# Reordered start-up of a fused two-layer graph kernel: weight loads and preparation, bias rows, and the early pieces of groups 0 and 1

A Trainium2 kernel in Tile, reviewed for correctness before it was run.

## The reference

~~~python
import numpy as np
import jax
import jax.numpy as jnp
def _softmax(x, axis=-1):
    return jax.nn.softmax(x, axis=axis)
def _gelu(x):
    return jax.nn.gelu(x, approximate=True)
def _silu(x):
    return jax.nn.silu(x)
def _sigmoid(x):
    return jax.nn.sigmoid(x)
def _layernorm(x, axis=-1, eps=1e-5):
    m = jnp.mean(x, axis=axis, keepdims=True)
    v = jnp.var(x, axis=axis, keepdims=True)
    return (x - m) / jnp.sqrt(v + eps)
def _scatter_add(tgt, idx, src, axis=0):
    return tgt.at[idx].add(src)
def _segment_sum(src, seg, n):
    return jax.ops.segment_sum(src, seg, n)
kernel_name = 'mk_adj_preln_d2_adj_64_eb52b3'
def setup_inputs(seed: int = 0):
    np.random.seed(seed)
    _w = jnp.asarray
    def _rec_inputs():
        import jax
        import jax.numpy as jnp
        _gk = jax.random.key(seed)
        x = -0.006082 + 1.001 * jax.random.normal(jax.random.fold_in(_gk, 1), (128, 128, 64), jnp.float32)
        _a = jax.random.bernoulli(jax.random.fold_in(_gk, 2), 0.0625, (128, 128, 128))
        _a = jnp.logical_or(_a, jnp.swapaxes(_a, -1, -2))
        _a = jnp.logical_or(_a, jnp.eye(128, dtype=bool))
        _af = _a.astype(jnp.float32)
        _af = _af * jax.random.uniform(jax.random.fold_in(_gk, 3), (128, 128, 128), jnp.float32, 0.05, 4.42607)
        adj = _af
        return x, adj
    x, adj = _rec_inputs()
    def _L0_gnn_setup():
        import jax, jax.numpy as jnp
        import numpy as np
        key = jax.random.key(seed)
        ks = jax.random.split(key, 6)
        B, N, F, H, O = (2, 512, 64, 192, 64)
        x = jax.random.normal(ks[0], (B, N, F), dtype=jnp.float32)
        adj = jax.random.normal(ks[1], (B, N, N), dtype=jnp.float32)
        W1 = jax.random.normal(ks[2], (2 * F, H), dtype=jnp.float32) * (1.0 / np.sqrt(2 * F))
        b1 = jax.random.normal(ks[3], (H,), dtype=jnp.float32) * 0.02
        W2 = jax.random.normal(ks[4], (H, O), dtype=jnp.float32) * (1.0 / np.sqrt(H))
        b2 = jax.random.normal(ks[5], (O,), dtype=jnp.float32) * 0.02
        return {'x': x, 'adj': adj, 'W1': W1, 'b1': b1, 'W2': W2, 'b2': b2}
    _L0_gnn_all = _L0_gnn_setup()
    _L0_gnn_in = {k: v for k, v in _L0_gnn_all.items() if k in ('W1', 'b1', 'W2', 'b2', )}
    del _L0_gnn_all
    def _L1_gnn_setup():
        import jax, jax.numpy as jnp
        import numpy as np
        B, N, F_IN, F_OUT = (32, 2048, 64, 64)
        key = jax.random.key(seed)
        k1, k2, k3 = jax.random.split(key, 3)
        vertices = jax.random.normal(k1, (B, N, F_IN), dtype=jnp.float32)
        g_mat = jax.random.uniform(k2, (B, N, N), dtype=jnp.float32)
        W = jax.random.normal(k3, (F_OUT, F_IN), dtype=jnp.float32) * (1.0 / np.sqrt(F_IN))
        return {'vertices': vertices, 'g_mat': g_mat, 'W': W}
    _L1_gnn_all = _L1_gnn_setup()
    _L1_gnn_in = {k: v for k, v in _L1_gnn_all.items() if k in ('W', )}
    del _L1_gnn_all
    return {
        "x": x,
        "adj": adj,
        "L0_gnn_W1": _L0_gnn_in["W1"],
        "L0_gnn_b1": _L0_gnn_in["b1"],
        "L0_gnn_W2": _L0_gnn_in["W2"],
        "L0_gnn_b2": _L0_gnn_in["b2"],
        "L1_gnn_W": _L1_gnn_in["W"],
    }
def reference(x, adj, L0_gnn_W1, L0_gnn_b1, L0_gnn_W2, L0_gnn_b2, L1_gnn_W):
    import jax
    import jax.numpy as jnp
    def _L0_gnn_ref(x, adj, W1, b1, W2, b2):
        import jax, jax.numpy as jnp
        import numpy as np
        F = x.shape[-1]
        mask = (adj > 0.0).astype(x.dtype)
        W1a, W1b = (W1[:F], W1[F:])
        xj_proj = x @ W1a
        diff = x[:, :, None, :] - x[:, None, :, :]
        h = jax.nn.relu(xj_proj[:, :, None, :] + diff @ W1b + b1)
        hm = jnp.einsum('bjkh,bjk->bjh', h, mask)
        deg = jnp.sum(mask, axis=-1)
        return hm @ W2 + deg[..., None] * b2
    def _L1_gnn_ref(vertices, g_mat, W):
        import jax, jax.numpy as jnp
        import numpy as np
        B, N, F_IN, F_OUT = (32, 2048, 64, 64)
        agg = jnp.einsum('bnm,bmf->bnf', g_mat, vertices)
        out = jnp.einsum('bnf,of->bno', agg, W)
        return out
    h = jnp.maximum(_layernorm(x, axis=-1), 0.0)
    x = x + _L0_gnn_ref(h, adj, L0_gnn_W1, L0_gnn_b1, L0_gnn_W2, L0_gnn_b2)
    h = jnp.maximum(_layernorm(x, axis=-1), 0.0)
    x = x + _L1_gnn_ref(h, adj, L1_gnn_W)
    return x
_drawn_inputs = setup_inputs
def setup_inputs(seed=0):
    import zlib
    import numpy as np
    out = dict(_drawn_inputs(seed))
    spreads = {}
    factors = {}
    for name, (base, spread) in spreads.items():
        noise = np.random.default_rng([zlib.crc32(name.encode()), seed]).standard_normal(out[name].shape)
        drawn = base * np.exp(spread * noise) if base else spread * noise
        out[name] = jnp.asarray(drawn.astype(out[name].dtype))
    for name, factor in factors.items():
        out[name] = (out[name] * factor).astype(out[name].dtype)
    return out
~~~

## The kernel before

This version passed the check below.

~~~python
from contextlib import ExitStack
import concourse.bass as bass
import concourse.tile as tile
from concourse import mybir
from concourse.masks import make_identity
from concourse._compat import with_exitstack
F32 = mybir.dt.float32
BF16 = mybir.dt.bfloat16
I32 = mybir.dt.int32
AF = mybir.ActivationFunctionType
ALU = mybir.AluOpType
AX = mybir.AxisListType
PSUM = bass.MemoryType.PSUM
BIG = 128.0
def dense_path(tc, x, adj, W1, b1, W2, b2, W, out):
    nc = tc.nc
    B, N, F = x.shape
    H = W1.shape[1]
    O = W2.shape[1]
    P = 128
    HC = H // 2
    NJ = 4
    EPS = 1e-5
    with ExitStack() as ctx:
        const = ctx.enter_context(tc.tile_pool(name="dconst", bufs=1))
        work = ctx.enter_context(tc.tile_pool(name="dwork", bufs=2))
        ps = ctx.enter_context(tc.tile_pool(name="dps", bufs=2, space=PSUM))
        ident = const.tile([P, P], F32, tag="dident", name="dident")
        make_identity(nc, ident)
        eps = const.tile([P, 1], F32, tag="deps", name="deps")
        nc.gpsimd.memset(eps, EPS)
        wa = const.tile([F, H], F32, tag="dwa", name="dwa")
        wb = const.tile([F, H], F32, tag="dwb", name="dwb")
        w2 = const.tile([HC, 2, O], F32, tag="dw2", name="dw2")
        b1c = const.tile([HC, 2], F32, tag="db1", name="db1")
        b2s = const.tile([P, O], F32, tag="db2", name="db2")
        wl = const.tile([O, F], F32, tag="dwl", name="dwl")
        wlt = const.tile([F, O], F32, tag="dwlt", name="dwlt")
        nc.sync.dma_start(wa, W1[0:F, :])
        nc.sync.dma_start(wb, W1[F : 2 * F, :])
        nc.sync.dma_start(w2, W2.rearrange("(c h) o -> h c o", h=HC))
        nc.sync.dma_start(b1c, b1.rearrange("(c h) -> h c", h=HC))
        nc.sync.dma_start(b2s, b2.unsqueeze(0).to_broadcast([P, O]))
        nc.sync.dma_start(wl, W)
        pw = ps.tile([F, O], F32, tag="dsm", name="dpw")
        nc.tensor.transpose(pw, wl, ident[0:O, 0:O])
        nc.vector.tensor_copy(wlt, pw)
        def norm(src, tag):
            sm = work.tile([P, 1], F32, tag="dsmm", name=f"dsm{tag}")
            nc.vector.tensor_reduce(sm, src, AX.X, ALU.add)
            mean = work.tile([P, 1], F32, tag="dmean", name=f"dmean{tag}")
            nc.vector.tensor_scalar(mean, sm, 1.0 / F, None, ALU.mult)
            xc = work.tile([P, F], F32, tag="dxc", name=f"dxc{tag}")
            nc.vector.tensor_scalar(xc, src, mean, None, ALU.subtract)
            sq = work.tile([P, F], F32, tag="dsq", name=f"dsq{tag}")
            nc.vector.tensor_tensor(sq, xc, xc, ALU.mult)
            vs = work.tile([P, 1], F32, tag="dvs", name=f"dvs{tag}")
            nc.vector.tensor_reduce(vs, sq, AX.X, ALU.add)
            sd = work.tile([P, 1], F32, tag="dsd", name=f"dsd{tag}")
            nc.scalar.activation(sd, vs, AF.Sqrt, bias=eps, scale=1.0 / F)
            rs = work.tile([P, 1], F32, tag="drs", name=f"drs{tag}")
            nc.vector.reciprocal(rs, sd)
            h = work.tile([P, F], F32, tag=f"dh{tag}", name=f"dh{tag}")
            nc.vector.tensor_scalar(h, xc, rs, 0.0, ALU.mult, ALU.max)
            return h
        with tc.For_i(0, B, 1) as b:
            xt = work.tile([P, F], F32, tag="dx", name="dx")
            nc.sync.dma_start(xt, x[bass.ds(b, 1)].rearrange("b n f -> n (b f)"))
            at = work.tile([P, N], F32, tag="dadj", name="dadj")
            nc.sync.dma_start(at, adj[bass.ds(b, 1)].rearrange("b j k -> j (b k)"))
            mask = work.tile([P, N], F32, tag="dmask", name="dmask")
            nc.vector.tensor_scalar(mask, at, 0.0, None, ALU.is_gt)
            h = norm(xt, "a")
            pt = ps.tile([P, P], F32, tag="dsm", name="dpt")
            nc.tensor.transpose(pt[0:F, :], h, ident)
            hT = work.tile([F, N], F32, tag="dhT", name="dhT")
            nc.vector.tensor_copy(hT, pt[0:F, :])
            pt2 = ps.tile([P, P], F32, tag="dsm", name="dpt2")
            nc.tensor.transpose(pt2, at, ident)
            aT = work.tile([P, N], F32, tag="daT", name="daT")
            nc.vector.tensor_copy(aT, pt2)
            mT = work.tile([P, N], F32, tag="dmT", name="dmT")
            nc.vector.tensor_scalar(mT, aT, 0.0, None, ALU.is_gt)
            Aq, Cq, hm = [], [], []
            for c in range(2):
                hs = slice(c * HC, (c + 1) * HC)
                pa = ps.tile([P, P], F32, tag="dsm", name=f"dpa{c}")
                nc.tensor.matmul(pa[0:HC, :], wa[:, hs], hT, start=True, stop=False)
                nc.tensor.matmul(pa[0:HC, :], wb[:, hs], hT, start=False, stop=True)
                a = work.tile([HC, N], F32, tag=f"dA{c}", name=f"dA{c}")
                nc.vector.tensor_scalar(a, pa[0:HC, :], b1c[:, c : c + 1], None, ALU.add)
                pc = ps.tile([P, P], F32, tag="dsm", name=f"dpc{c}")
                nc.tensor.matmul(pc[0:HC, :], wb[:, hs], hT, start=True, stop=True)
                cc = work.tile([HC, N], F32, tag=f"dC{c}", name=f"dC{c}")
                nc.vector.tensor_copy(cc, pc[0:HC, :])
                Aq.append(a)
                Cq.append(cc)
                hm.append(work.tile([HC, N], F32, tag=f"dhm{c}", name=f"dhm{c}"))
            for jb in range(N // NJ):
                mk = ps.tile([HC, NJ, N], F32, tag="dmk", name=f"dmk{jb}")
                for i in range(NJ):
                    j = jb * NJ + i
                    nc.tensor.matmul(
                        mk[:, i, :],
                        ident[:, j : j + 1].to_broadcast([P, HC]),
                        mask,
                        start=True,
                        stop=True,
                    )
                js = slice(jb * NJ, (jb + 1) * NJ)
                for c in range(2):
                    t = work.tile([HC, NJ, N], F32, tag="dt", name=f"dt{jb}_{c}")
                    nc.vector.tensor_tensor(
                        t,
                        Aq[c][:, js].unsqueeze(2).to_broadcast([HC, NJ, N]),
                        Cq[c].unsqueeze(1).to_broadcast([HC, NJ, N]),
                        ALU.subtract,
                    )
                    tf = t.rearrange("p j k -> p (j k)")
                    nc.vector.scalar_tensor_tensor(
                        tf, tf, 0.0, mk.rearrange("p j k -> p (j k)"), ALU.max, ALU.mult
                    )
                    nc.vector.tensor_reduce(hm[c][:, js], t, AX.X, ALU.add)
            py = ps.tile([P, O], F32, tag="dy", name="dpy")
            for c in range(2):
                nc.tensor.matmul(py, hm[c], w2[:, c, :], start=c == 0, stop=False)
            nc.tensor.matmul(py, mT, b2s, start=False, stop=True)
            x1 = work.tile([P, F], F32, tag="dx1", name="dx1")
            nc.vector.tensor_tensor(x1, py, xt, ALU.add)
            h2 = norm(x1, "b")
            pg = ps.tile([P, P], F32, tag="dsm", name="dpg")
            nc.tensor.matmul(pg[0:F, :], h2, aT, start=True, stop=True)
            ag = work.tile([F, N], F32, tag="dag", name="dag")
            nc.vector.tensor_copy(ag, pg[0:F, :])
            po = ps.tile([P, O], F32, tag="dy", name="dpo")
            nc.tensor.matmul(po, ag, wlt, start=True, stop=True)
            ot = work.tile([P, O], F32, tag="dot", name="dot")
            nc.vector.tensor_tensor(ot, po, x1, ALU.add)
            nc.sync.dma_start(out[bass.ds(b, 1)].rearrange("b n o -> n (b o)"), ot)
@with_exitstack
def kernel_body(
    ctx: ExitStack,
    tc: tile.TileContext,
    x: bass.AP,
    adj: bass.AP,
    W1: bass.AP,
    b1: bass.AP,
    W2: bass.AP,
    b2: bass.AP,
    W: bass.AP,
    out: bass.AP,
):
    nc = tc.nc
    def mm(*args, **kw):
        return tc.keep_in_program_order(nc.tensor.matmul(*args, **kw))
    def tp(*args, **kw):
        return tc.keep_in_program_order(nc.tensor.transpose(*args, **kw))
    B, N, F = x.shape
    H = W1.shape[1]
    O = W2.shape[1]
    P = 128
    G = 4
    NG = B // G
    D = 6
    E = 128
    Q = 4
    QN = N // Q
    JH = 64
    ND = D * JH
    C0 = 128
    C1 = H - C0
    K3 = 3 * QN
    EPS = 1e-5
    assert N == P and F == 64 and O == F and C1 == 64 and B == NG * G
    flag = ctx.enter_context(tc.tile_pool(name="flag", bufs=1))
    ovf = flag.tile([P, G], F32, tag="ovf", name="ovf")
    nc.vector.memset(ovf, 0.0)
    ovi = flag.tile([1, 1], I32, tag="ovi", name="ovi")
    with ExitStack() as main:
        const = main.enter_context(tc.tile_pool(name="const", bufs=1))
        loads = main.enter_context(tc.tile_pool(name="loads", bufs=2))
        grp = main.enter_context(tc.tile_pool(name="grp", bufs=2))
        one = main.enter_context(tc.tile_pool(name="one", bufs=1))
        tmp = main.enter_context(tc.tile_pool(name="tmp", bufs=2))
        ps_g = main.enter_context(tc.tile_pool(name="ps_g", bufs=3, space=PSUM))
        ps_m = main.enter_context(tc.tile_pool(name="ps_m", bufs=2, space=PSUM))
        def gtile(name):
            return ps_g.tile([P, 2, 512], F32, tag="g", name=name)
        def mtile(name):
            return ps_m.tile([P, 512], F32, tag="m", name=name)
        ident = const.tile([P, P], F32, tag="ident", name="ident")
        make_identity(nc, ident)
        identb = const.tile([P, P], BF16, tag="identb", name="identb")
        nc.vector.tensor_copy(identb, ident)
        id32 = const.tile([P, QN], F32, tag="id32", name="id32")
        nc.vector.tensor_reduce(
            id32, ident.rearrange("p (q j) -> p j q", q=Q), AX.X, ALU.add
        )
        id3 = const.tile([P, QN], BF16, tag="id3", name="id3")
        nc.vector.tensor_copy(id3, id32)
        eps = const.tile([P, 1], F32, tag="eps", name="eps")
        nc.gpsimd.memset(eps, EPS)
        ones = const.tile([P, P], F32, tag="ones", name="ones")
        nc.gpsimd.memset(ones, 1.0)
        oneb = const.tile([P, P], BF16, tag="oneb", name="oneb")
        nc.vector.memset(oneb, 1.0)
        moneb = const.tile([P, P], BF16, tag="moneb", name="moneb")
        nc.vector.memset(moneb, -1.0)
        upper = const.tile([P, P], F32, tag="upper", name="upper")
        nc.gpsimd.affine_select(
            upper, ones, pattern=[[1, P]], base=0, channel_multiplier=-1,
            compare_op=ALU.is_gt, fill=0.0,
        )
        upb = const.tile([P, P], BF16, tag="upb", name="upb")
        nc.vector.tensor_copy(upb, upper)
        trib = const.tile([P, P], BF16, tag="trib", name="trib")
        nc.vector.scalar_tensor_tensor(trib, ident, BIG, upper, ALU.mult, ALU.add)
        triq = const.tile([P, P], BF16, tag="triq", name="triq")
        nc.vector.memset(triq, 0.0)
        for q in range(Q):
            s = slice(q * QN, (q + 1) * QN)
            nc.vector.tensor_copy(triq[s, s], trib[s, s])
        iov = const.tile([P, E], F32, tag="iov", name="iov")
        nc.gpsimd.iota(
            iov, pattern=[[1, E]], base=0, channel_multiplier=0,
            allow_small_or_imprecise_dtypes=True,
        )
        ioe = const.tile([P, E], F32, tag="ioe", name="ioe")
        nc.vector.tensor_scalar(ioe, iov, BIG, None, ALU.add)
        wa2 = const.tile([P, H], F32, tag="wa2", name="wa2")
        wb2 = const.tile([P, H], F32, tag="wb2", name="wb2")
        w2a = const.tile([C0, O], F32, tag="w2a", name="w2a")
        w2h = const.tile([C0, O], F32, tag="w2h", name="w2h")
        w2bd = const.tile([P, 2, O], F32, tag="w2bd", name="w2bd")
        wl1 = const.tile([P, P], F32, tag="wl1", name="wl1")
        wl1t = const.tile([P, P], F32, tag="wl1t", name="wl1t")
        b2s = const.tile([P, O], F32, tag="b2s", name="b2s")
        b1c = const.tile([P, 1], F32, tag="b1c", name="b1c")
        b1d = const.tile([P, 1], F32, tag="b1d", name="b1d")
        bias = const.tile([P, H + O], F32, tag="bias", name="bias")
        nc.vector.memset(w2bd, 0.0)
        nc.vector.memset(wl1, 0.0)
        for p in range(2):
            s = slice(p * F, (p + 1) * F)
            nc.scalar.dma_start(wa2[s, :], W1[0:F, :])
            nc.scalar.dma_start(wb2[s, :], W1[F : 2 * F, :])
            nc.scalar.dma_start(w2bd[s, p, :], W2[C0:H, :])
            nc.scalar.dma_start(wl1[s, s], W)
            nc.scalar.dma_start(b1d[s, :], b1[C0:H].unsqueeze(1))
        nc.scalar.dma_start(w2a, W2[0:C0, :])
        nc.scalar.dma_start(b2s, b2.unsqueeze(0).to_broadcast([P, O]))
        nc.scalar.dma_start(bias[:, 0:H], b1.unsqueeze(0).to_broadcast([P, H]))
        nc.scalar.dma_start(b1c, b1[0:C0].unsqueeze(1))
        nc.vector.tensor_scalar(w2h, w2a, 0.5, None, ALU.mult)
        wp = const.tile([P, 2 * H + O], F32, tag="wp", name="wp")
        wab = wp[:, H : 2 * H]
        nc.vector.tensor_scalar(wp[:, 0:H], wb2, -1.0, None, ALU.mult)
        nc.vector.tensor_tensor(wab, wa2, wb2, ALU.add)
        pw = mtile("pw")
        tp(pw[:, 0:P], wab[:, 0:C0], ident)
        wT = one.tile([P, P], F32, tag="wT", name="wT")
        nc.vector.tensor_copy(wT, pw[:, 0:P])
        pc = mtile("pc")
        mm(pc[:, 0:O], wT, w2h, start=True, stop=True)
        nc.vector.tensor_copy(wp[:, 2 * H : 2 * H + O], pc[:, 0:O])
        b1x = one.tile([P, P], F32, tag="b1x", name="b1x")
        nc.vector.tensor_copy(b1x, b1c.to_broadcast([P, P]))
        pb = mtile("pb")
        mm(pb[:, 0:O], b1x, w2h, start=True, stop=True)
        nc.vector.tensor_tensor(bias[:, H : H + O], pb[:, 0:O], b2s, ALU.add)
        pl = mtile("pl")
        tp(pl[:, 0:P], wl1, ident)
        nc.vector.tensor_copy(wl1t, pl[:, 0:P])
        biasp = const.tile([P, H + O], BF16, tag="biasp", name="biasp")
        nc.vector.memset(biasp, 0.0)
        left = bias
        for i in range(3):
            pt = one.tile([P, H + O], BF16, tag=f"bp{i}", name=f"bp{i}")
            nc.vector.tensor_copy(pt, left)
            nc.vector.tensor_copy(biasp[i * 32 : i * 32 + 1, :], pt[i * 32 : i * 32 + 1, :])
            if i < 2:
                nxt = one.tile([P, H + O], F32, tag=f"br{i}", name=f"br{i}")
                nc.vector.tensor_tensor(nxt, left, pt, ALU.subtract)
                left = nxt
        groups: dict[int, dict] = {}
        def bc(t, n, axis):
            shape = list(t.shape)
            shape.insert(axis, n)
            return t.unsqueeze(axis).to_broadcast(shape)
        def norm_a(src, u):
            st = tmp.tile([P, G, 6], F32, tag="st", name=f"st{u}")
            mv = tmp.tile([P, G, 2], F32, tag="mv", name=f"mv{u}")
            for b in range(G):
                nc.vector.bn_stats(st[:, b, :], src[:, b, :])
            for b in range(G):
                nc.vector.bn_aggr(mv[:, b, :], st[:, b, :])
            return mv
        def norm_b(src, mv, to, u):
            sd = tmp.tile([P, G], F32, tag="sd", name=f"sd{u}")
            nc.scalar.activation(sd, mv[:, :, 1], AF.Sqrt, bias=eps)
            rs = tmp.tile([P, G], F32, tag="rs", name=f"rs{u}")
            nc.vector.reciprocal(rs, sd)
            mr = tmp.tile([P, G], F32, tag="mr", name=f"mr{u}")
            nc.vector.scalar_tensor_tensor(mr, mv[:, :, 0], -1.0, rs, ALU.mult, ALU.mult)
            for b in range(G):
                nc.scalar.activation(
                    to(b), src[:, b, :], AF.Relu, bias=mr[:, b : b + 1], scale=rs[:, b : b + 1]
                )
        def load(g):
            d = groups[g] = {}
            d["x"] = loads.tile([P, G, F], F32, tag="x", name=f"x{g}", bufs=3)
            nc.sync.dma_start(d["x"], x[g * G : (g + 1) * G].rearrange("b n f -> n b f"))
            d["adj"] = loads.tile([P, G, N], F32, tag="adj", name=f"adj{g}")
            nc.sync.dma_start(d["adj"], adj[g * G : (g + 1) * G].rearrange("b j k -> j b k"))
        def pre_adj(g):
            d = groups[g]
            pt = mtile(f"pt{g}")
            for b in range(G):
                tp(pt[:, b * N : (b + 1) * N], d["adj"][:, b, :], ident)
            d["adjT"] = grp.tile([P, G, N], F32, tag="adjT", name=f"adjT{g}", bufs=3)
            nc.scalar.activation(
                d["adjT"].rearrange("k b j -> k (b j)"), pt, AF.Copy
            )
            d["maskT"] = grp.tile([P, G, N], BF16, tag="maskT", name=f"maskT{g}")
            nc.vector.tensor_scalar(d["maskT"], d["adjT"], 0.0, None, ALU.is_gt)
            d["mv"] = norm_a(d["x"], f"a{g}")
        def pre_norm(g):
            d = groups[g]
            d["h"] = tmp.tile([P, 2, 2, F], F32, tag="h", name=f"h{g}")
            norm_b(d["x"], d["mv"], lambda b: d["h"][:, b % 2, b // 2, :], f"a{g}")
        def pre_rank(g):
            d = groups[g]
            pq = mtile(f"pq{g}")
            mm(
                pq, triq, d["maskT"].rearrange("k b j -> k (b j)"), start=True, stop=True
            )
            d["qs"] = grp.tile([P, G, N], BF16, tag="qs", name=f"qs{g}")
            qf = d["qs"].rearrange("k b j -> k (b j)")
            nc.scalar.activation(qf, pq, AF.Copy)
            d["ov"] = grp.tile([P, G, N], BF16, tag="ov", name=f"ov{g}")
            nc.vector.tensor_scalar(d["ov"], d["qs"], float(D) + BIG, None, ALU.is_ge)
        def pre_slots(g):
            d = groups[g]
            d["S"] = one.tile([P, D, G * N], BF16, tag="S", name=f"S{g}")
            d["S3"] = grp.tile([K3, Q, D, G * N], BF16, tag="S3", name=f"S3{g}")
            for i in range(D):
                nc.vector.tensor_scalar(
                    d["S"][:, i, :], d["qs"].rearrange("k b j -> k (b j)"),
                    float(i) + BIG, None, ALU.is_equal,
                )
            for q in range(Q):
                for part in range(3):
                    nc.sync.dma_start(
                        d["S3"][part * QN : (part + 1) * QN, q],
                        d["S"][q * QN : (q + 1) * QN],
                    )
        def pre_hT(g):
            d = groups[g]
            ph = mtile(f"ph{g}")
            for r in range(2):
                tp(
                    ph[:, r * N : (r + 1) * N],
                    d["h"][:, r].rearrange("n p f -> n (p f)"),
                    ident,
                )
            d["hT"] = tmp.tile([P, 2, N], F32, tag="hT", name=f"hT{g}")
            nc.scalar.activation(
                d["hT"].rearrange("p r n -> p (r n)"), ph[:, 0 : 2 * N], AF.Copy
            )
        def pre_count(g):
            d = groups[g]
            pd = mtile(f"pd{g}")
            for b in range(G):
                mm(
                    pd[:, b : b + 1], d["maskT"][:, b, :], oneb[:, 0:1], start=True, stop=True
                )
                mm(
                    pd[:, G + b : G + b + 1], d["ov"][:, b, :], oneb[:, 0:1], start=True, stop=True
                )
            d["dn"] = grp.tile([P, 2, G], F32, tag="dn", name=f"dn{g}")
            nc.vector.tensor_copy(d["dn"].rearrange("j t b -> j (t b)"), pd[:, 0 : 2 * G])
            d["nb"] = tmp.tile([P, G], BF16, tag="nb", name=f"nb{g}")
            nc.vector.tensor_copy(d["nb"], d["dn"][:, 1])
        def pre_pads(g):
            d = groups[g]
            pn = mtile(f"pn{g}")
            for t, w in (("maskT", oneb), ("ov", moneb)):
                mm(
                    pn, w, d[t].rearrange("k b j -> k (b j)"), start=t == "maskT", stop=t == "ov"
                )
            d["np0"] = grp.tile([P, G, N], F32, tag="np0", name=f"np0{g}", bufs=1)
            nc.scalar.activation(
                d["np0"].rearrange("p b j -> p (b j)"), pn, AF.Copy, bias=-float(Q * D)
            )
            nc.gpsimd.tensor_tensor(d["ra0"], d["ra0"], d["np0"], ALU.mult)
            for p in range(2):
                s = slice(p * C1, (p + 1) * C1)
                nc.gpsimd.tensor_tensor(
                    d["ra1"][s], d["ra1"][s], d["np0"][s, 2 * p : 2 * p + 2], ALU.mult
                )
        def pre_proj(g, r):
            d = groups[g]
            if r == 0:
                d["ca"] = grp.tile([P, 3, 2, G, H], BF16, tag="ca", name=f"ca{g}")
                d["e"] = grp.tile([P, G, O], F32, tag="e", name=f"e{g}", bufs=3)
            pp = gtile(f"pp{g}_{r}")
            for p in range(2):
                s = slice(p * F, (p + 1) * F)
                mm(
                    pp[:, p, 0 : 2 * H + O], d["hT"][s, r], wp[s, :],
                    start=True, stop=False, skip_group_check=True,
                )
            for p in range(2):
                mm(
                    pp[:, p, H : 2 * H + O], oneb, biasp,
                    start=False, stop=True, skip_group_check=True,
                )
            x = pp[:, :, 0 : 2 * H].rearrange("n p (t u) -> n p t u", t=2)
            parts = [
                d["ca"][:, i].rearrange("n t (p r) u -> n r p t u", p=2)[:, r] for i in range(3)
            ]
            nc.scalar.activation(parts[0], x, AF.Copy)
            rest = tmp.tile([P, 2, 2, H], F32, tag="rest", name=f"rest{g}_{r}")
            nc.vector.tensor_tensor(rest, x, parts[0], ALU.subtract)
            for p in range(2):
                b = 2 * p + r
                nc.vector.scalar_tensor_tensor(
                    d["e"][:, b], pp[:, p, 2 * H : 2 * H + O], d["dn"][:, 0, b : b + 1],
                    d["x"][:, b], ALU.mult, ALU.add,
                )
            nc.scalar.activation(parts[1], rest, AF.Copy)
            nc.gpsimd.tensor_tensor(parts[2], rest, parts[1], ALU.subtract)
        def pre_stack(g):
            d = groups[g]
            d["k3"] = grp.tile([K3, Q, 2, G, H], BF16, tag="k3", name=f"k3{g}")
            for q in range(Q):
                for part in range(3):
                    nc.sync.dma_start(
                        d["k3"][part * QN : (part + 1) * QN, q],
                        d["ca"][q * QN : (q + 1) * QN, part],
                    )
        def pre_ra(g):
            d = groups[g]
            d["ra0"] = grp.tile([P, G, N], F32, tag="ra0", name=f"ra0{g}")
            d["ra1"] = grp.tile([P, 2, N], F32, tag="ra1", name=f"ra1{g}")
            halves = [slice(p * F, (p + 1) * F) for p in range(2)]
            pr = gtile(f"pr{g}")
            for p, s in enumerate(halves):
                mm(
                    pr[:, p, 0 : 2 * N].rearrange("h (r n) -> h r n", r=2),
                    wab[s, 0:C0], d["hT"][s], start=True, stop=True,
                )
            for p, s in enumerate(halves):
                mm(
                    pr[s, p, 2 * N : 4 * N].rearrange("h (r n) -> h r n", r=2),
                    wab[s, C0:H], d["hT"][s], start=True, stop=True,
                )
            nc.scalar.activation(
                d["ra0"].rearrange("h (p r) n -> h p (r n)", p=2), pr[:, :, 0 : 2 * N],
                AF.Abs, bias=b1c,
            )
            for p, s in enumerate(halves):
                nc.scalar.activation(
                    d["ra1"][s].rearrange("h r n -> h (r n)"),
                    pr[s, p, 2 * N : 4 * N], AF.Relu, bias=b1d[s],
                )
        def pre_edge_a(g):
            d = groups[g]
            pv = mtile(f"pv{g}")
            mm(pv[:, 0:G], upb, d["nb"], start=True, stop=True)
            mm(pv[:, G : 2 * G], oneb, d["nb"], start=True, stop=True)
            nc.vector.tensor_tensor(ovf, ovf, pv[:, G : 2 * G], ALU.max)
            d["half"] = tmp.tile([P, G], F32, tag="half", name=f"half{g}")
            nc.vector.tensor_scalar(d["half"], d["dn"][:, 1], -0.5, 0.5, ALU.mult, ALU.add)
            mid = tmp.tile([P, G], F32, tag="mid", name=f"mid{g}")
            nc.vector.tensor_tensor(mid, d["half"], pv[:, 0:G], ALU.subtract)
            d["et"] = tmp.tile([P, G, E], F32, tag="et", name=f"et{g}", bufs=1)
            for b in range(G):
                nc.scalar.activation(d["et"][:, b, :], iov, AF.Abs, bias=mid[:, b : b + 1])
        def pre_place(g):
            d = groups[g]
            pj = mtile(f"pj{g}")
            for b in range(G):
                mm(
                    pj[:, b * N : (b + 1) * N], d["ov"][:, b, :], trib,
                    start=b == 0, stop=False, skip_group_check=True,
                )
            mm(
                pj.rearrange("j (b k) -> j b k", b=G), upb, bc(d["nb"], N, 2),
                start=False, stop=True, skip_group_check=True,
            )
            d["qj"] = tmp.tile([P, G, N], BF16, tag="qj", name=f"qj{g}", bufs=1)
            nc.scalar.activation(d["qj"].rearrange("j b k -> j (b k)"), pj, AF.Copy)
        def pre_edge_b(g):
            d = groups[g]
            for b in range(G):
                nc.scalar.activation(
                    d["et"][:, b, :], d["et"][:, b, :], AF.Relu, bias=d["half"][:, b : b + 1]
                )
            d["R"] = grp.tile([P, G, E], BF16, tag="R", name=f"R{g}")
            nc.scalar.activation(d["R"], d["et"], AF.Relu, bias=ones[:, 0:1], scale=-1.0)
        def pre_edge_c(g):
            d = groups[g]
            pr = mtile(f"prt{g}")
            for b in range(G):
                mm(
                    pr[:, b * N : (b + 1) * N], d["R"][:, b, :], identb, start=True, stop=True
                )
            d["RT"] = grp.tile([P, G, N], F32, tag="RT", name=f"RT{g}")
            nc.scalar.activation(d["RT"].rearrange("e b j -> e (b j)"), pr, AF.Copy)
        def pre_edge_d(g):
            d = groups[g]
            pg = mtile(f"pgq{g}")
            for b in range(G):
                mm(
                    pg[:, b * E : (b + 1) * E], d["qj"][:, b, :], d["R"][:, b, :],
                    start=True, stop=True,
                )
            d["S2"] = grp.tile([P, G, E], BF16, tag="S2", name=f"S2{g}")
            nc.vector.tensor_tensor(
                d["S2"], pg.rearrange("k (b e) -> k b e", b=G), bc(ioe, G, 1), ALU.is_equal
            )
        def edge_x(g, r):
            d = groups[g]
            if r == 0:
                d["X"] = grp.tile([P, G, H], F32, tag="X", name=f"X{g}", bufs=1)
            px = mtile(f"px{g}_{r}")
            for p in range(2):
                b = 2 * p + r
                for t, one_hot in enumerate(("S2", "R")):
                    for i in range(3):
                        mm(
                            px[:, p * H : (p + 1) * H], d[one_hot][:, b, :], d["ca"][:, i, t, b],
                            start=t + i == 0, stop=t + i == 3,
                        )
            pxv = px[:, 0 : 2 * H].rearrange("e (p u) -> e p u", p=2)
            nc.scalar.activation(d["X"][:, r::2, 0:C0], pxv[:, :, 0:C0], AF.Abs)
            nc.scalar.activation(d["X"][:, r::2, C0:H], pxv[:, :, C0:H], AF.Relu)
        def edge_sum(g):
            d = groups[g]
            ph = mtile(f"pe0{g}")
            for b in range(G):
                o = ph[:, b * N : (b + 1) * N]
                mm(
                    o, d["X"][:, b, 0:C0], d["RT"][:, b, :], start=True, stop=False
                )
                for i in range(3):
                    mm(
                        o, d["ca"][:, i, 0, b, 0:C0], d["maskT"][:, b, :],
                        start=False, stop=i == 2,
                    )
            d["u0"] = tmp.tile([P, G, N], F32, tag="u0", name=f"u0{g}", bufs=1)
            nc.vector.tensor_tensor(
                d["u0"], ph.rearrange("h (b j) -> h b j", b=G), d["ra0"], ALU.add
            )
        def edge_sum1(g):
            d = groups[g]
            ph = mtile(f"pe1{g}")
            for b in (0, 2, 1, 3):
                p, r = b // 2, b % 2
                mm(
                    ph[p * C1 : (p + 1) * C1, r * N : (r + 1) * N], d["X"][:, b, C0:H],
                    d["RT"][:, b, :], start=True, stop=True,
                )
            d["u1"] = tmp.tile([P, 2, N], F32, tag="u1", name=f"u1{g}", bufs=1)
            nc.vector.tensor_tensor(
                d["u1"], ph[:, 0 : 2 * N].rearrange("h (r j) -> h r j", r=2), d["ra1"], ALU.add
            )
        def post0(g):
            d = groups[g]
            py = mtile(f"py{g}")
            d["py"] = py
            for i, t in enumerate((d["u0"], d["hm0"][:, 0], d["hm0"][:, 1])):
                for p in range(2):
                    s = slice(p * O, (p + 1) * O)
                    mm(
                        py[s, 0 : 2 * N], w2h,
                        t[:, 2 * p : 2 * p + 2].rearrange("h r j -> h (r j)"),
                        start=i == 0, stop=False, skip_group_check=True,
                    )
            w = w2bd.rearrange("h p o -> h (p o)")
            for i, t in enumerate(("u1", "hm1")):
                mm(
                    py[:, 0 : 2 * N], w, d[t].rearrange("h r j -> h (r j)"),
                    start=False, stop=i == 1, skip_group_check=True,
                )
            d["ys"] = tmp.tile([P, 2, N], F32, tag="ys", name=f"ys{g}")
            nc.scalar.activation(
                d["ys"].rearrange("p r j -> p (r j)"), py[:, 0 : 2 * N], AF.Copy
            )
        def post1(g):
            d = groups[g]
            pt = mtile(f"pty{g}")
            for r in range(2):
                tp(pt[:, r * N : (r + 1) * N], d["ys"][:, r], ident)
            d["x1"] = grp.tile([P, G, F], F32, tag="x1", name=f"x1{g}")
            nc.vector.tensor_tensor(
                d["x1"].rearrange("j (p r) o -> j r p o", p=2),
                pt[:, 0 : 2 * N].rearrange("j (r p o) -> j r p o", r=2, p=2),
                d["e"].rearrange("j (p r) o -> j r p o", p=2),
                ALU.add,
            )
            d["mv"] = norm_a(d["x1"], f"b{g}")
        def post2(g):
            d = groups[g]
            d["h2"] = tmp.tile([P, G, F], F32, tag="h2", name=f"h2{g}")
            norm_b(d["x1"], d["mv"], lambda b: d["h2"][:, b, :], f"b{g}")
        def post3(g):
            d = groups[g]
            pg = mtile(f"pga{g}")
            for b in (0, 2, 1, 3):
                p, r = b // 2, b % 2
                mm(
                    pg[p * F : (p + 1) * F, r * N : (r + 1) * N], d["h2"][:, b], d["adjT"][:, b],
                    start=True, stop=True,
                )
            d["agg"] = tmp.tile([P, 2, N], F32, tag="agg", name=f"agg{g}")
            nc.scalar.activation(
                d["agg"].rearrange("p r n -> p (r n)"), pg[:, 0 : 2 * N], AF.Copy
            )
        def post4(g):
            d = groups.pop(g)
            po = mtile(f"po{g}")
            por = po[:, 0 : G * O].rearrange("j (p r o) -> j r p o", p=2, r=2)
            for r in range(2):
                mm(por[:, r], d["agg"][:, r], wl1t, start=True, stop=True)
            ot = tmp.tile([P, G, O], F32, tag="ot", name=f"ot{g}")
            nc.vector.tensor_tensor(
                ot, po[:, 0 : G * O].rearrange("j (b o) -> j b o", b=G), d["x1"], ALU.add
            )
            nc.sync.dma_start(out[g * G : (g + 1) * G].rearrange("b n o -> n b o"), ot)
        class Job:
            def __init__(self, g, kind, b, jh, qp):
                self.g, self.kind, self.b, self.jh, self.qp = g, kind, b, jh, qp
                self.gt = gtile(f"g{g}_{kind}_{b}_{jh}_{qp}")
                if kind == 0:
                    self.parts = [(b, slice(0, C0), slice(0, P))]
                else:
                    self.parts = [
                        (2 * p + b, slice(C0, H), slice(p * C1, (p + 1) * C1)) for p in range(2)
                    ]
            def cols(self, rows, i):
                return self.gt[rows, i, 0:ND].rearrange("h (d j) -> h d j", d=D)
            def fill(self):
                d = groups[self.g]
                j0 = self.jh * JH
                for i in range(2):
                    q = 2 * self.qp + i
                    for b, us, rows in self.parts:
                        mm(
                            self.cols(rows, i), d["k3"][:, q, 0, b, us],
                            d["S3"][:, q, :, b * N + j0 : b * N + j0 + JH],
                            start=True, stop=False, skip_group_check=True,
                        )
                for w in range(2):
                    for i in range(2):
                        for b, us, rows in self.parts:
                            mm(
                                self.cols(rows, i)[:, :, w * QN : (w + 1) * QN],
                                d["k3"][:, 2 * self.jh + w, 1, b, us], bc(id3[0:K3, :], D, 1),
                                start=False, stop=w == 1, skip_group_check=True,
                            )
            def drain(self):
                g, b, jh, qp = self.g, self.b, self.jh, self.qp
                d = groups[g]
                js = slice(jh * JH, (jh + 1) * JH)
                if self.kind == 0:
                    if "hm0" not in d:
                        d["hm0"] = grp.tile([P, 2, G, N], F32, tag="hm0", name=f"hm0{g}")
                    nc.vector.tensor_reduce(
                        d["hm0"][:, qp, b, js],
                        self.gt[:, :, 0:ND].rearrange("h i (d j) -> h j i d", d=D),
                        AX.XY, ALU.add, apply_absolute_value=True,
                    )
                    return
                key = f"T{b}_{jh}"
                if key not in d:
                    d[key] = tmp.tile([P, 2, 2 * D, JH], F32, tag="T", name=f"{key}_{g}", bufs=2)
                    d[key + "n"] = 0
                nc.scalar.activation(
                    d[key][:, qp].rearrange("h (i d) j -> h i d j", i=2),
                    self.gt[:, :, 0:ND].rearrange("h i (d j) -> h i d j", d=D),
                    AF.Relu,
                )
                d[key + "n"] += 1
                if d[key + "n"] == 2:
                    if "hm1" not in d:
                        d["hm1"] = grp.tile([P, 2, N], F32, tag="hm1", name=f"hm1{g}")
                    t = d[key].rearrange("h q d j -> h (q d) j")
                    n = 4 * D
                    while n > 3:
                        n //= 2
                        nc.gpsimd.tensor_tensor(t[:, 0:n], t[:, 0:n], t[:, n : 2 * n], ALU.add)
                    nc.gpsimd.tensor_tensor(t[:, 0], t[:, 0], t[:, 1], ALU.add)
                    nc.gpsimd.tensor_tensor(d["hm1"][:, b, js], t[:, 0], t[:, 2], ALU.add)
        AHEAD = {
            2: (pre_adj,),
            3: (pre_norm,),
            4: (pre_rank, pre_slots,),
            5: (pre_hT,),
            6: (pre_count,),
            8: (lambda g: pre_proj(g, 0),),
            9: (lambda g: pre_proj(g, 1), pre_stack,),
            13: (pre_edge_a,),
            14: (pre_place,),
            20: (pre_edge_b,),
            22: (pre_edge_d,),
            23: (pre_ra, pre_pads, pre_edge_c,),
        }
        OWN = {
            3: (lambda g: edge_x(g, 0),),
            5: (lambda g: edge_x(g, 1),),
            9: (edge_sum1,),
            11: (edge_sum,),
        }
        BEHIND = {
            5: (post0,),
            7: (post1,),
            18: (post2,),
            19: (post3,),
            23: (post4,),
        }
        T = 24
        def pieces(table, t, g):
            if 0 <= g < NG:
                for f in table.get(t, ()):
                    f(g)
        load(0)
        for t in range(T):
            pieces(AHEAD, t, 0)
        for g in range(NG):
            if g + 1 < NG:
                load(g + 1)
            for t in range(T):
                i, k = divmod(t, 6)
                r, jh = divmod(i, 2)
                k, qp = divmod(k, 2)
                job = Job(g, 1, r, jh, qp) if k == 2 else Job(g, 0, 2 * k + r, jh, qp)
                job.fill()
                job.drain()
                pieces(OWN, t, g)
                pieces(BEHIND, t, g - 1)
                pieces(AHEAD, t, g + 1)
        for t in range(T):
            pieces(BEHIND, t, NG - 1)
        om = one.tile([P, 1], F32, tag="om", name="om")
        nc.vector.tensor_reduce(om, ovf, AX.X, ALU.max)
        nc.vector.tensor_scalar(ovi, om[0:1, :], float(E), None, ALU.is_gt)
    over = nc.values_load(ovi[0:1, 0:1], min_val=0, max_val=1)
    with tc.If(over > 0):
        dense_path(tc, x, adj, W1, b1, W2, b2, W, out)
_INS = ["x", "adj", "L0_gnn_W1", "L0_gnn_b1", "L0_gnn_W2", "L0_gnn_b2", "L1_gnn_W"]
_OUTS = [((128, 128, 64), "float32")]
def kernel(**inputs):
    import numpy as _np
    import concourse.bacc as _bacc
    import concourse.tile as _tile
    from concourse import mybir as _mybir
    from concourse.bass_utils import run_bass_kernel_spmd as _run
    nc = _bacc.Bacc("TRN2", target_bir_lowering=False, num_devices=1)
    arrays, args = {}, []
    for name in _INS:
        a = _np.ascontiguousarray(inputs[name])
        arrays[f"in_{name}_dram"] = a
        args.append(nc.dram_tensor(f"in_{name}_dram", a.shape, _mybir.dt.from_np(a.dtype), kind="ExternalInput").ap())
    for i, (shape, dtype) in enumerate(_OUTS):
        dt = _mybir.dt.from_np(_np.dtype(dtype))
        args.append(nc.dram_tensor(f"out_{i}_dram", shape, dt, kind="ExternalOutput").ap())
    with _tile.TileContext(nc) as tc:
        kernel_body(tc, *args)
    r = _run(nc, [arrays], core_ids=[0])
    got = tuple(r.results[0][f"out_{i}_dram"] for i in range(len(_OUTS)))
    return got[0]
~~~

## The change

The change shortens the time before the first main job. Input loads go ahead of the weight loads, weight preparation is split into three steps that interleave with group 0's preparation, and a dummy Sqrt brings in the activation table early. Group 0's edge work, which the first jobs do not need, moves into the first trips of the main loop. Part of group 1's preparation moves ahead of that loop. The bias rows are now built in both 64-partition halves, so that each bias matmul contracts over 64 rows only.

~~~diff
--- before.py
+++ after.py
@@ -187,8 +187,16 @@
         def gtile(name):
             return ps_g.tile([P, 2, 512], F32, tag="g", name=name)
         def mtile(name):
             return ps_m.tile([P, 512], F32, tag="m", name=name)
+        eps = const.tile([P, 1], F32, tag="eps", name="eps")
+        nc.gpsimd.memset(eps, EPS)
+        first = const.tile([P, 1], F32, tag="first", name="first")
+        nc.scalar.activation(first, eps, AF.Sqrt)
+        w2bd = const.tile([P, 2, O], F32, tag="w2bd", name="w2bd")
+        nc.vector.memset(w2bd, 0.0)
+        wl1 = const.tile([P, P], F32, tag="wl1", name="wl1")
+        nc.vector.memset(wl1, 0.0)
         ident = const.tile([P, P], F32, tag="ident", name="ident")
         make_identity(nc, ident)
         identb = const.tile([P, P], BF16, tag="identb", name="identb")
         nc.vector.tensor_copy(identb, ident)
@@ -197,10 +205,10 @@
             id32, ident.rearrange("p (q j) -> p j q", q=Q), AX.X, ALU.add
         )
         id3 = const.tile([P, QN], BF16, tag="id3", name="id3")
         nc.vector.tensor_copy(id3, id32)
-        eps = const.tile([P, 1], F32, tag="eps", name="eps")
-        nc.gpsimd.memset(eps, EPS)
+        id64 = const.tile([P, 4], F32, tag="id64", name="id64")
+        nc.vector.tensor_tensor(id64, ident[:, 0:4], ident[:, F : F + 4], ALU.add)
         ones = const.tile([P, P], F32, tag="ones", name="ones")
         nc.gpsimd.memset(ones, 1.0)
         oneb = const.tile([P, P], BF16, tag="oneb", name="oneb")
         nc.vector.memset(oneb, 1.0)
@@ -226,63 +234,67 @@
             allow_small_or_imprecise_dtypes=True,
         )
         ioe = const.tile([P, E], F32, tag="ioe", name="ioe")
         nc.vector.tensor_scalar(ioe, iov, BIG, None, ALU.add)
-        wa2 = const.tile([P, H], F32, tag="wa2", name="wa2")
-        wb2 = const.tile([P, H], F32, tag="wb2", name="wb2")
+        w1 = const.tile([P, 2, H], F32, tag="w1", name="w1")
         w2a = const.tile([C0, O], F32, tag="w2a", name="w2a")
         w2h = const.tile([C0, O], F32, tag="w2h", name="w2h")
-        w2bd = const.tile([P, 2, O], F32, tag="w2bd", name="w2bd")
-        wl1 = const.tile([P, P], F32, tag="wl1", name="wl1")
         wl1t = const.tile([P, P], F32, tag="wl1t", name="wl1t")
         b2s = const.tile([P, O], F32, tag="b2s", name="b2s")
         b1c = const.tile([P, 1], F32, tag="b1c", name="b1c")
         b1d = const.tile([P, 1], F32, tag="b1d", name="b1d")
         bias = const.tile([P, H + O], F32, tag="bias", name="bias")
-        nc.vector.memset(w2bd, 0.0)
-        nc.vector.memset(wl1, 0.0)
-        for p in range(2):
-            s = slice(p * F, (p + 1) * F)
-            nc.scalar.dma_start(wa2[s, :], W1[0:F, :])
-            nc.scalar.dma_start(wb2[s, :], W1[F : 2 * F, :])
-            nc.scalar.dma_start(w2bd[s, p, :], W2[C0:H, :])
-            nc.scalar.dma_start(wl1[s, s], W)
-            nc.scalar.dma_start(b1d[s, :], b1[C0:H].unsqueeze(1))
-        nc.scalar.dma_start(w2a, W2[0:C0, :])
-        nc.scalar.dma_start(b2s, b2.unsqueeze(0).to_broadcast([P, O]))
-        nc.scalar.dma_start(bias[:, 0:H], b1.unsqueeze(0).to_broadcast([P, H]))
-        nc.scalar.dma_start(b1c, b1[0:C0].unsqueeze(1))
-        nc.vector.tensor_scalar(w2h, w2a, 0.5, None, ALU.mult)
         wp = const.tile([P, 2 * H + O], F32, tag="wp", name="wp")
         wab = wp[:, H : 2 * H]
-        nc.vector.tensor_scalar(wp[:, 0:H], wb2, -1.0, None, ALU.mult)
-        nc.vector.tensor_tensor(wab, wa2, wb2, ALU.add)
-        pw = mtile("pw")
-        tp(pw[:, 0:P], wab[:, 0:C0], ident)
-        wT = one.tile([P, P], F32, tag="wT", name="wT")
-        nc.vector.tensor_copy(wT, pw[:, 0:P])
-        pc = mtile("pc")
-        mm(pc[:, 0:O], wT, w2h, start=True, stop=True)
-        nc.vector.tensor_copy(wp[:, 2 * H : 2 * H + O], pc[:, 0:O])
-        b1x = one.tile([P, P], F32, tag="b1x", name="b1x")
-        nc.vector.tensor_copy(b1x, b1c.to_broadcast([P, P]))
-        pb = mtile("pb")
-        mm(pb[:, 0:O], b1x, w2h, start=True, stop=True)
-        nc.vector.tensor_tensor(bias[:, H : H + O], pb[:, 0:O], b2s, ALU.add)
-        pl = mtile("pl")
-        tp(pl[:, 0:P], wl1, ident)
-        nc.vector.tensor_copy(wl1t, pl[:, 0:P])
         biasp = const.tile([P, H + O], BF16, tag="biasp", name="biasp")
-        nc.vector.memset(biasp, 0.0)
-        left = bias
-        for i in range(3):
-            pt = one.tile([P, H + O], BF16, tag=f"bp{i}", name=f"bp{i}")
-            nc.vector.tensor_copy(pt, left)
-            nc.vector.tensor_copy(biasp[i * 32 : i * 32 + 1, :], pt[i * 32 : i * 32 + 1, :])
-            if i < 2:
-                nxt = one.tile([P, H + O], F32, tag=f"br{i}", name=f"br{i}")
-                nc.vector.tensor_tensor(nxt, left, pt, ALU.subtract)
-                left = nxt
+        def weight_loads():
+            nc.sync.dma_start(w2a, W2[0:C0, :])
+            nc.sync.dma_start(b1c, b1[0:C0].unsqueeze(1))
+            for p in range(2):
+                s = slice(p * F, (p + 1) * F)
+                nc.sync.dma_start(w1[s], W1.rearrange("(t f) h -> f t h", t=2))
+            nc.sync.dma_start(bias[:, 0:H], b1.unsqueeze(0).to_broadcast([P, H]))
+            nc.sync.dma_start(b2s, b2.unsqueeze(0).to_broadcast([P, O]))
+            for p in range(2):
+                s = slice(p * F, (p + 1) * F)
+                nc.sync.dma_start(w2bd[s, p, :], W2[C0:H, :])
+                nc.sync.dma_start(wl1[s, s], W)
+                nc.sync.dma_start(b1d[s, :], b1[C0:H].unsqueeze(1))
+        def weights_a():
+            nc.vector.tensor_tensor(wab, w1[:, 0], w1[:, 1], ALU.add)
+            nc.vector.tensor_scalar(wp[:, 0:H], w1[:, 1], -1.0, None, ALU.mult)
+            nc.vector.tensor_scalar(w2h, w2a, 0.5, None, ALU.mult)
+            pw = mtile("pw")
+            tp(pw[:, 0:P], wab[:, 0:C0], ident)
+            wT = one.tile([P, P], F32, tag="wT", name="wT")
+            nc.vector.tensor_copy(wT, pw[:, 0:P])
+            pc = mtile("pc")
+            mm(pc[:, 0:O], wT, w2h, start=True, stop=True)
+            nc.vector.tensor_copy(wp[:, 2 * H : 2 * H + O], pc[:, 0:O])
+        def weights_b():
+            b1x = one.tile([P, P], F32, tag="b1x", name="b1x")
+            nc.vector.tensor_copy(b1x, b1c.to_broadcast([P, P]))
+            pb = mtile("pb")
+            mm(pb[:, 0:O], b1x, w2h, start=True, stop=True)
+            nc.vector.tensor_tensor(bias[:, H : H + O], pb[:, 0:O], b2s, ALU.add)
+            left = bias
+            for i in range(3):
+                pt = one.tile([P, H + O], BF16, tag=f"bp{i}", name=f"bp{i}")
+                nc.vector.tensor_copy(pt, left)
+                if i == 0:
+                    nc.vector.tensor_scalar(biasp, pt, id64[:, i : i + 1], None, ALU.mult)
+                else:
+                    nc.vector.scalar_tensor_tensor(
+                        biasp, pt, id64[:, i : i + 1], biasp, ALU.mult, ALU.add
+                    )
+                if i < 2:
+                    nxt = one.tile([P, H + O], F32, tag=f"br{i}", name=f"br{i}")
+                    nc.vector.tensor_tensor(nxt, left, pt, ALU.subtract)
+                    left = nxt
+        def weights_c():
+            pl = mtile("pl")
+            tp(pl[:, 0:P], wl1, ident)
+            nc.vector.tensor_copy(wl1t, pl[:, 0:P])
         groups: dict[int, dict] = {}
         def bc(t, n, axis):
             shape = list(t.shape)
             shape.insert(axis, n)
@@ -296,9 +308,11 @@
                 nc.vector.bn_aggr(mv[:, b, :], st[:, b, :])
             return mv
         def norm_b(src, mv, to, u):
             sd = tmp.tile([P, G], F32, tag="sd", name=f"sd{u}")
-            nc.scalar.activation(sd, mv[:, :, 1], AF.Sqrt, bias=eps)
+            sq = nc.scalar.activation(sd, mv[:, :, 1], AF.Sqrt, bias=eps)
+            if u == "a1":
+                tc.keep_in_program_order(sq)
             rs = tmp.tile([P, G], F32, tag="rs", name=f"rs{u}")
             nc.vector.reciprocal(rs, sd)
             mr = tmp.tile([P, G], F32, tag="mr", name=f"mr{u}")
             nc.vector.scalar_tensor_tensor(mr, mv[:, :, 0], -1.0, rs, ALU.mult, ALU.mult)
@@ -322,9 +336,10 @@
                 d["adjT"].rearrange("k b j -> k (b j)"), pt, AF.Copy
             )
             d["maskT"] = grp.tile([P, G, N], BF16, tag="maskT", name=f"maskT{g}")
             nc.vector.tensor_scalar(d["maskT"], d["adjT"], 0.0, None, ALU.is_gt)
-            d["mv"] = norm_a(d["x"], f"a{g}")
+            if "mv" not in d:
+                d["mv"] = norm_a(d["x"], f"a{g}")
         def pre_norm(g):
             d = groups[g]
             d["h"] = tmp.tile([P, 2, 2, F], F32, tag="h", name=f"h{g}")
             norm_b(d["x"], d["mv"], lambda b: d["h"][:, b % 2, b // 2, :], f"a{g}")
@@ -379,9 +394,13 @@
                 )
             d["dn"] = grp.tile([P, 2, G], F32, tag="dn", name=f"dn{g}")
             nc.vector.tensor_copy(d["dn"].rearrange("j t b -> j (t b)"), pd[:, 0 : 2 * G])
             d["nb"] = tmp.tile([P, G], BF16, tag="nb", name=f"nb{g}")
-            nc.vector.tensor_copy(d["nb"], d["dn"][:, 1])
+            nc.vector.tensor_copy(d["nb"], pd[:, G : 2 * G])
+            d["half"] = tmp.tile([P, G], F32, tag="half", name=f"half{g}")
+            nc.vector.tensor_scalar(
+                d["half"], pd[:, G : 2 * G], -0.5, 0.5, ALU.mult, ALU.add
+            )
         def pre_pads(g):
             d = groups[g]
             pn = mtile(f"pn{g}")
             for t, w in (("maskT", oneb), ("ov", moneb)):
@@ -410,10 +429,11 @@
                     pp[:, p, 0 : 2 * H + O], d["hT"][s, r], wp[s, :],
                     start=True, stop=False, skip_group_check=True,
                 )
             for p in range(2):
-                mm(
-                    pp[:, p, H : 2 * H + O], oneb, biasp,
+                s = slice(p * F, (p + 1) * F)
+                mm(
+                    pp[:, p, H : 2 * H + O], oneb[s, :], biasp[s, :],
                     start=False, stop=True, skip_group_check=True,
                 )
             x = pp[:, :, 0 : 2 * H].rearrange("n p (t u) -> n p t u", t=2)
             parts = [
@@ -432,10 +452,10 @@
             nc.gpsimd.tensor_tensor(parts[2], rest, parts[1], ALU.subtract)
         def pre_stack(g):
             d = groups[g]
             d["k3"] = grp.tile([K3, Q, 2, G, H], BF16, tag="k3", name=f"k3{g}")
-            for q in range(Q):
-                for part in range(3):
+            for part in range(3):
+                for q in range(Q):
                     nc.sync.dma_start(
                         d["k3"][part * QN : (part + 1) * QN, q],
                         d["ca"][q * QN : (q + 1) * QN, part],
                     )
@@ -469,10 +489,8 @@
             pv = mtile(f"pv{g}")
             mm(pv[:, 0:G], upb, d["nb"], start=True, stop=True)
             mm(pv[:, G : 2 * G], oneb, d["nb"], start=True, stop=True)
             nc.vector.tensor_tensor(ovf, ovf, pv[:, G : 2 * G], ALU.max)
-            d["half"] = tmp.tile([P, G], F32, tag="half", name=f"half{g}")
-            nc.vector.tensor_scalar(d["half"], d["dn"][:, 1], -0.5, 0.5, ALU.mult, ALU.add)
             mid = tmp.tile([P, G], F32, tag="mid", name=f"mid{g}")
             nc.vector.tensor_tensor(mid, d["half"], pv[:, 0:G], ALU.subtract)
             d["et"] = tmp.tile([P, G, E], F32, tag="et", name=f"et{g}", bufs=1)
             for b in range(G):
@@ -723,22 +741,44 @@
         T = 24
         def pieces(table, t, g):
             if 0 <= g < NG:
                 for f in table.get(t, ()):
-                    f(g)
+                    if (f, g) not in early:
+                        f(g)
         load(0)
-        for t in range(T):
-            pieces(AHEAD, t, 0)
+        weight_loads()
+        pre_adj(0)
+        weights_a()
+        pre_norm(0)
+        pre_rank(0)
+        pre_slots(0)
+        weights_b()
+        pre_hT(0)
+        pre_count(0)
+        load(1)
+        pre_proj(0, 0)
+        pre_proj(0, 1)
+        pre_stack(0)
+        early = {(f, 1) for f in (pre_adj, pre_norm, pre_hT)}
+        pre_adj(1)
+        pre_edge_a(0)
+        pre_place(0)
+        pre_norm(1)
+        pre_hT(1)
+        weights_c()
+        FIRST = {0: pre_edge_b, 1: pre_edge_c, 2: pre_edge_d, 4: pre_ra, 5: pre_pads}
         for g in range(NG):
-            if g + 1 < NG:
+            if 0 < g < NG - 1:
                 load(g + 1)
             for t in range(T):
                 i, k = divmod(t, 6)
                 r, jh = divmod(i, 2)
                 k, qp = divmod(k, 2)
                 job = Job(g, 1, r, jh, qp) if k == 2 else Job(g, 0, 2 * k + r, jh, qp)
                 job.fill()
                 job.drain()
+                if g == 0 and t in FIRST:
+                    FIRST[t](0)
                 pieces(OWN, t, g)
                 pieces(BEHIND, t, g - 1)
                 pieces(AHEAD, t, g + 1)
         for t in range(T):
~~~

## The check

The check is the build for the chip, then a run in the instruction-level simulator with its race detector on. The run must end, and the outputs must be finite and agree with the reference within bounds. The ways it can end:

A. it passes
B. a data race: two accesses to the same memory (SBUF, PSUM or DRAM) that nothing orders, a PSUM bank conflict among them
C. a semaphore race: a wait that different increments can meet, or an increment or clear that is not ordered with a wait and can change what the wait sees
D. deadlock or hang: instructions wait on each other for ever, whether the build finds the cycle, the simulator stops, or the run times out
E. NaN or inf turns up in an output or on the way
F. wrong values: finite, but they differ from the reference by more than the check allows
G. a read of memory that was never written or still holds another tile's data, or an access out of bounds
H. the build refuses the kernel: no space, an operand or instruction that the hardware rules do not allow, or a check of the builder such as low-precision accumulation
I. the chip stops the program with an error

## The review, before the run

**Slots and order (deadlock).** Matmuls and transposes stay in program order. A slot cycle therefore needs a tile whose last access lies behind the first write of the tile that takes its slot. The tags whose order changed:
- `m` (2 slots): pt0, pw, pc, pq0, pb, ph0, pd0, pt1, pv0, pj0, ph1, pl. Each is written and fully read inside its own function.
- `g` (3 slots): pp0_0 and pp0_1 come before the loop. `pr0` now falls after job 4 has drained. Each is drained where it is filled.
- `hT` (2): hT0 is last read by `pre_ra(0)` at g=0, t=4. hT2 is first written at g=1, t=5.
- `maskT` (2): maskT0 is last read by `edge_sum(0)` at g=0, t=11. maskT2 comes at g=1, t=2.
- `et`, `qj`, `np0` (1 each): last reads at t=0, 2 and 5 of g=0; next writes at t=13, 14 and 23.
- `half` (2) is now born in `pre_count`. half0 is last read at t=0 of g=0, and half2 comes at g=1, t=6.
- `S` (1): S0 is read only by the DMAs of `pre_slots(0)`.
- `adj` (2) and `x` (3): `load(1)` is early, and `0 < g < NG - 1` loads groups 2 to 31 once each.

All slot edges point forward, so there is no cycle.

**Coverage of pieces.** Group 0 gets every AHEAD function: nine before the loop (`pre_proj` twice) and five through `FIRST`. `pre_edge_d` at t=2 precedes `edge_x` at t=3. `pre_ra` at t=4 and `pre_pads` at t=5 precede `edge_sum1` at t=9. Group 1's three early functions are skipped later by `(f, g) not in early`, and `early` is bound before the first call to `pieces`. The test `"mv" not in d` is always true in `pre_adj`, so it is harmless.

**Bias rows.** `id64` has ones at (i, i) and (64+i, i). `biasp` therefore carries part 0 in rows 0 and 64, part 1 in rows 1 and 65, part 2 in rows 2 and 66, and zeros elsewhere. The first `tensor_scalar` writes the whole tile, so the in-place adds read initialised memory. Adding a zero in bf16 is exact. `oneb[s, :]` against `biasp[s, :]` sums three parts per half, the same bias as before.

**PSUM in `pre_proj`.** Half p writes bank p only, and both its matmuls use the same 64-row tile. No two row tiles share a bank. The `start=True` matmul covers columns 0 to 447 and the bias matmul accumulates on 192 to 447.

**Weights.** `W1.rearrange("(t f) h -> f t h", t=2)` gives [64, 2, 192], matching `w1[s]`. `w1[:, 0]` is W1a and `w1[:, 1]` is W1b, so `wab` and the negated block keep their values. The zeroing of `w2bd` and `wl1` precedes their DMAs, and Tile orders the overlapping writes. `bias` is complete before it is split.

**Counts.** `nb` and `half` now read `pd` directly. The columns G to 2G are written, and integers up to 128 are exact in bf16.

**Space.** `w1` replaces two tiles of the same total size. `id64` and `first` add a few dozen bytes per partition. A tally of all tags gives about 201 KiB of the roughly 208 KiB that the Trainium skill's SBUF page leaves usable. PSUM still uses 6 + 2 banks.

**Smaller points.** `pre_stack` only permutes the same twelve DMAs. `first` is written and never read. Sqrt without a bias takes the same default as the existing Abs and Relu calls.

**Least trust.** `tc.keep_in_program_order(sq)` puts a ScalarE instruction under an ordering call so far used only for TensorE. If the call orders across engines, `sq` sits after the `pj` matmuls and before the transposes of `pre_hT(1)`. It needs only `mv1`, `eps` and a free `sd` slot, all produced earlier, so no cycle forms. If it orders per engine, `sq` can only sit behind ScalarE work traced earlier, so no cycle forms there either. A refusal by the builder is the remaining risk.

Chances: A 0.88, B 0.02, C 0.01, D 0.03, E 0.005, F 0.02, G 0.01, H 0.02, I 0.005.

Forecast: A

## The result

The version passed the check. It also gave the right result on a Trainium2 chip.

## Which parts matter

Each of these was run through the same check:

- the change without its part at lines 300 to 326 (from `nc.scalar.activation(sd, mv[:, :, 1], AF.Sqrt, bias=eps)`) of the kernel before: passed the check

## Why

The change keeps the pieces of work and mostly alters when they are traced. Three things have to hold: each value is written before it is read, each slot's next writer comes after its last reader, and the rebuilt bias rows carry the same sum.

**Trace order.** Tile derives its waits from the order of the code. `weights_a()` and `weights_b()` come before `pre_proj(0, 0)`, the first reader of the whole `wp` and of `biasp`. `weights_c()` comes before the loop, and `wl1t` is first read by `post4(0)` at g=1, t=23. These are plain tiles, so a preparation call placed after its reader would have meant a read of unwritten memory (not run).

Pieces that pass results through `d[...]` are guarded differently. `pre_pads` before `pre_ra` would miss `d["ra0"]`, and `edge_x` before `pre_edge_d` would miss `d["S2"]`. Both would stop in Python while the kernel is traced (not run). The order in `FIRST`, with `edge_x` at t=3 and t=5, avoids both.

**Slots.** The `hT` tag shows how this is checked. It has two slots, and hT0 and hT1 are both filled before the loop. In code order the holder's last reader is `pre_ra(0)` at g=0, t=4. The next writer, `pre_hT(2)`, follows at g=1, t=5, so it waits only on earlier work. Had `pre_ra(0)` been moved behind `pre_hT(2)`, `pre_pads(0)` at g=0, t=5 would already have missed `d["ra0"]` and stopped the trace in Python (not run). The `half` tag is safe in the same way, with its last read for group 0 at g=0, t=0 and the third tile born at g=1, t=6.

**Loads.** `load(0)` and `load(1)` stand before the loop, and `if 0 < g < NG - 1:` loads groups 2 to 31 once each. The old condition would have loaded group 1 again and replaced its dictionary, which already holds `maskT` and `hT` (not run).

**Bias rows.** The old rows sat at 0, 32 and 64, and the matmul contracted over all 128. The new matmul takes `oneb[s, :]` and `biasp[s, :]`, 64 rows per half. `ident[:, 0:4]` plus `ident[:, F : F + 4]` puts a one at rows i and 64+i of column i, so each half holds all three parts. The old rows with the new slices would have given half 0 two parts and half 1 one: finite wrong values (not run). The first pass writes all of `biasp`, so the later adds read written bytes, and adding zero is exact.

**PSUM.** In `pre_proj` both matmuls of half p use the same 64 rows and write bank p. The `start=True` matmul covers columns 0 to 447, so the bias matmul adds onto columns already written in its own group.

**The separate run.** Without the part that pins the Sqrt of `"a1"` and tests `"mv" not in d`, the kernel passed as well. By this check, that part is therefore neither needed for correctness nor harmful.

**Not settled.** No other part was left out alone, so the remaining reasons rest on reading. The runs do not show whether `tc.keep_in_program_order(sq)` orders across engines or only within ScalarE. Nothing printed shows whether the check's data ever reached `dense_path`, which the change does not touch.

## On a chip

A chip run was made and gave the right result. By the Trainium skill's page "PSUM — Partial Sum Buffer", the hardware does not arbitrate bank collisions, and a wrongly cleared accumulation bit gives wrong numbers with no error. The check looks for both: it lists a PSUM bank conflict under B, and it compares the outputs with the reference. Nothing shown says how many chip runs were made or whether they took the overflow path.

## The review in hindsight

The forecast was right. What decided it was naming, for tags such as `hT`, `maskT` and `half`, the last read and the next first write by group and trip, and then checking that `id64` puts every bias part into both halves. The list passes over other tags that moved too, such as `mv`, `h` and `R`.

One count is wrong. The review says "nine before the loop (`pre_proj` twice)". The code has ten functions there: `pre_adj`, `pre_norm`, `pre_rank`, `pre_slots`, `pre_hT`, `pre_count`, `pre_proj`, `pre_stack`, `pre_edge_a` and `pre_place`. With the five in `FIRST` they make the fifteen of `AHEAD`, so the conclusion that nothing is missing stands.

The place given least trust, `tc.keep_in_program_order(sq)`, did no harm: the kernel passes with it and without it. The review was right that every producer of `sq` stands earlier in the code.

## What to carry to other kernels

When start-up work is reordered, list every piece that used to run and tick each one off in the new order. Then give, for each tag that now lives longer, its last reader and the next first writer in code order. When a contraction over all partitions is cut to one half of them, with no other half added to it, check that the half holds every nonzero row the full sum used to find. Keep matmuls of one tiling mode that write one bank and quadrant on the same row tile, or put a wait or an explicit drain between them, since the Trainium skill's PSUM page says different row tiles may not write one bank at the same time.
